# A change to a kernel

A Trainium2 kernel in Tile for eight cores. Each change is traced through the code before it is run; then its result is given, and at the end why.

## The inputs

From the reference program:

~~~python
kernel_name = 'mk_xattn_ffn_d1_seqx_r4_1f0990'
~~~

The reference program's inputs, by name, type and shape, before any split over the cores:

~~~text
x: bfloat16 [16, 256, 512]
ctx_2048: bfloat16 [16, 256, 512]
L0_xattn_Wq: bfloat16 [512, 512]
L0_xattn_bq: bfloat16 [512]
L0_xattn_Wk: bfloat16 [512, 512]
L0_xattn_bk: bfloat16 [512]
L0_xattn_Wv: bfloat16 [512, 512]
L0_xattn_bv: bfloat16 [512]
L0_xattn_Wo: bfloat16 [512, 512]
L0_xattn_bo: bfloat16 [512]
L0_ffn_gate_weight: bfloat16 [8, 512]
L0_ffn_gate_up_weights: bfloat16 [8, 704, 512]
L0_ffn_down_weights: bfloat16 [8, 512, 352]
L0_ffn_shared_gate_up: bfloat16 [1408, 512]
L0_ffn_shared_down: bfloat16 [512, 704]
~~~

## The kernel

This version passes the check below. Parts that the changes do not touch are left out, as marked.

~~~python
import concourse.bass as bass
import concourse.tile as tile
from concourse import mybir
from concourse.masks import make_identity
BF = mybir.dt.bfloat16
F32 = mybir.dt.float32
U32 = mybir.dt.uint32
ALU = mybir.AluOpType
ACTF = mybir.ActivationFunctionType
AX = mybir.AxisListType
R8 = ("core_a", "core_b", "hbm")
GROUPS = [list(range(8))]
NEG = -1.0e30
CAP = 128
NS = 8 * CAP
def input_shard_spec():
    return {
        "x": (R8, None, None),
        "ctx_2048": (R8, None, None),
        "L0_ffn_gate_up_weights": (R8, None, None),
        "L0_ffn_down_weights": (R8, None, None),
        "L0_ffn_shared_gate_up": (R8, None),
        "L0_ffn_shared_down": (R8, None),
    }
def kernel(tc, ins, outs):
    nc = tc.nc
    out = outs[0]
    D = 512
    x_d = ins["x"][:, :, :].rearrange("a s d -> (a s) d").rearrange("(t p) d -> p t d", p=128)
    c_d = ins["ctx_2048"][:, :, :].rearrange("a s d -> (a s) d").rearrange("(t p) d -> p t d", p=128)
    xs = [nc.dram_tensor("xs_scratch%d" % b, [NS, D], BF) for b in range(2)]
    ys = [nc.dram_tensor("ys_scratch%d" % b, [NS, D], BF) for b in range(2)]
    from contextlib import ExitStack
    with ExitStack() as es:
        const = es.enter_context(tc.sbuf_pool(name="const", bufs=1))
        wts = es.enter_context(tc.sbuf_pool(name="wts", bufs=1))
        sml = es.enter_context(tc.sbuf_pool(name="sml", bufs=2))
        psp = es.enter_context(tc.psum_pool(name="ps", bufs=2))
        work_cm = tc.sbuf_pool(name="work", bufs=2)
        work = work_cm.__enter__()
        early_cm = tc.sbuf_pool(name="early", bufs=1)
        early = early_cm.__enter__()
        big_cm = tc.psum_pool(name="psbig", bufs=1)
        bigp = big_cm.__enter__()
        ones = const.tile([128, 128], BF, name="ones")
        nc.vector.memset(ones[:], 1.0)
        ident = const.tile([128, 128], BF, name="ident")
        make_identity(nc, ident[:])
        ctx_sb = wts.tile([128, 4, D], BF, name="ctx_sb", tag="cx")
        x_sb = wts.tile([128, 4, D], BF, name="x_sb", tag="xx")
        wn = {n: early.tile([128, 4, D], BF, name="wn_" + n, tag="wn", bufs=3) for n in "kqvo"}
        dn_w = early.tile([128, 4, D], BF, name="dn_n", tag="wn", bufs=3)
        dn_n = dn_w[:].rearrange("p a b -> p (a b)")[:, 0:4 * 352].rearrange("p (c f) -> p c f", c=4)
        wsrc = {n: ins["L0_xattn_W" + n][:, :].rearrange("(c p) d -> p c d", p=128) for n in "kvqo"}
        gu_n = wts.tile([128, 6, D], BF, name="gu_n", tag="gs")
        sgu_n = early.tile([128, 2, D], BF, name="sgu_n")
        sd_n = early.tile([64, 704], BF, name="sd_n")
        gw_n = early.tile([8, D], BF, name="gw_n")
        brow = early.tile([128, 3, D], BF, name="brow")
        bo_bc = early.tile([128, D], BF, name="bo_bc")
# ... lines 61 to 79 left out
        nc.sync.dma_start(out=wn["o"][:], in_=wsrc["o"])
        nc.sync.dma_start(out=dn_n, in_=ins["L0_ffn_down_weights"][0, :, :].rearrange("(c p) f -> p c f", p=128))
        mhalf = const.tile([128, 2], F32, name="mhalf")
        nc.vector.memset(mhalf[:], -0.5)
        sel = const.tile([128, 4, 2, 16], BF, name="sel")
        nc.vector.memset(sel[:], 0.0)
        nc.gpsimd.affine_select(out=sel[:], in_=sel[:], pattern=[[0, 4], [-1, 2], [0, 16]],
                                compare_op=ALU.not_equal, fill=1.0, base=0, channel_multiplier=1)
        mneg = const.tile([128, 8, 2, 16], BF, name="mneg")
        nc.vector.memset(mneg[:], NEG)
        nc.gpsimd.affine_select(out=mneg[:], in_=mneg[:], pattern=[[0, 8], [-1, 2], [0, 16]],
                                compare_op=ALU.not_equal, fill=0.0, base=0, channel_multiplier=1)
        zrow = early.tile([128, D], BF, name="zrow")
        nc.vector.memset(zrow[:], 0.0)
        econst = const.tile([128, 2, 8], F32, name="econst")
        nc.vector.memset(econst[:], 2.718281828459045)
        upper = const.tile([128, 128], BF, name="upper")
        iota8 = const.tile([128, 8], F32, name="iota8")
        ebase = const.tile([128, 8], F32, name="ebase")
        def late_consts():
            nc.gpsimd.affine_select(out=upper[:], in_=ones[:], pattern=[[1, 128]],
                                    compare_op=ALU.is_gt, fill=0.0, base=0, channel_multiplier=-1)
            nc.gpsimd.iota(iota128[:], pattern=[[1, 128]], base=0, channel_multiplier=0, allow_small_or_imprecise_dtypes=True)
            nc.gpsimd.iota(iota8[:], pattern=[[1, 8]], base=0, channel_multiplier=0, allow_small_or_imprecise_dtypes=True)
            nc.gpsimd.iota(ebase[:], pattern=[[CAP, 8]], base=0, channel_multiplier=0, allow_small_or_imprecise_dtypes=True)
        flip = [0]
        def evac(o, i):
            flip[0] ^= 1
            if flip[0]:
                nc.vector.tensor_copy(o, i)
            else:
                nc.scalar.copy(o, i)
        def ln_stats(src, nm):
            st = sml.tile([128, 2, 6], F32, name="st" + nm)
            mv = sml.tile([128, 2, 2], F32, name="mv" + nm)
            rs = sml.tile([128, 2], F32, name="rs" + nm)
            for t in range(2):
                nc.vector.bn_stats(st[:, t], src[:, t])
            for t in range(2):
                nc.vector.bn_aggr(mv[:, t], st[:, t])
            nc.vector.tensor_scalar(out=rs[:], in0=mv[:, :, 1], scalar1=1e-5, scalar2=None, op0=ALU.add)
            nc.gpsimd.tensor_tensor(out=rs[:], in0=rs[:], in1=mhalf[:], op=ALU.pow)
            return mv, rs
        def ln_norm(dst, src, mr):
            mv, rs = mr
            for t in range(2):
                nc.vector.tensor_scalar(out=dst[:, t], in0=src[:, t], scalar1=mv[:, t, 0:1], scalar2=rs[:, t:t + 1],
                                        op0=ALU.subtract, op1=ALU.mult)
        def tok_T(src, dst, b):
            tp = psp.tile([128, 4, 2, 128], BF, name="tp", tag="tp")
            for t in range(2):
                for c in range(4):
                    nc.tensor.transpose(tp[:, c, t, :], src[:, t, c * 128:(c + 1) * 128], ident[:])
            return tp
        def w_T(src, dst, act=False):
            for c2 in range(2):
                tp = psp.tile([128, 2, 4, 128], BF, name="tp", tag="tp")
                for c in range(2):
                    for r in range(4):
                        nc.tensor.transpose(tp[:, c, r, :], src[:, r, (c2 * 2 + c) * 128:(c2 * 2 + c + 1) * 128], ident[:])
                (nc.vector.tensor_copy if act is None or (c2 and not act) else nc.scalar.copy)(dst[:, c2 * 2:c2 * 2 + 2, :], tp[:].rearrange("p c r k -> p c (r k)"))
        ctxT = early.tile([128, 4, D], BF, name="ctxT")
        ctxV = {}
        wT = {n: early.tile([128, 4, D], BF, name="wT_" + n, tag="wT", bufs=3) for n in "kqvo"}
        xnT = early.tile([128, 4, D], BF, name="xnT")
        KT = early.tile([128, 4, D], BF, name="KT")
        QT = early.tile([128, 4, D], BF, name="QT")
        V2 = early.tile([128, 4, D], BF, name="V2")
        x1 = wts.tile([128, 4, D], F32, name="x1")
        xn = early.tile([128, 4, D], BF, name="xn")
        def project(n, lhs, bias_idx):
            p = psp.tile([128, D], F32, name="mm", tag="mm")
            for c in range(4):
                nc.tensor.matmul(p[:], lhsT=lhs(c), rhs=wT[n][:, c, :], start=(c == 0), stop=(c == 3 and bias_idx is None))
            if bias_idx is not None:
                nc.tensor.matmul(p[:], lhsT=ones[:], rhs=brow[:, bias_idx, :], start=False, stop=True)
            return p
        def do_K(t):
            p = project("k", lambda c: ctxT[:, c, t * 128:(t + 1) * 128], 0)
            s = work.tile([128, D], BF, name="k_sb", tag="pj", bufs=3)
            nc.scalar.copy(s[:], p[:])
            nc.vector.transpose(KT[:, t, :].rearrange("p (q h) -> p h q", h=16), s[:])
        def do_Q(t):
            p = project("q", lambda c: xnT[:, c, t * 128:(t + 1) * 128], 2)
            s = work.tile([128, D], BF, name="q_sb", tag="pj", bufs=3)
            nc.scalar.copy(s[:], p[:])
            nc.vector.transpose(QT[:, t, :].rearrange("p (q h) -> p h q", h=16), s[:])
        def do_V(t):
            return do_V2(t, do_V1(t))
        def do_V1(t):
            p = project("v", lambda c: ctxV[t // 2][:, c, (t % 2) * 128:(t % 2 + 1) * 128], 1)
            s = work.tile([128, D], BF, name="v_sb", tag="vsb", bufs=2)
            nc.scalar.copy(s[:], p[:])
            return s
        def do_V2(t, s):
            vt = work.tile([128, D], BF, name="vt", tag="pj", bufs=3)
            nc.vector.transpose(vt[:], s[:])
            nc.vector.transpose(V2[:, t, :], vt[:].rearrange("p (g b s) -> p b s g", g=16, s=2))
        def ctx_T(b):
            tp = tok_T(ctx_sb[:, 2 * b:2 * b + 2], None, b)
            nc.vector.tensor_copy(ctxT[:, :, b * 256:(b + 1) * 256], tp[:].rearrange("p c t k -> p c (t k)"))
            ctxV[b] = early.tile([128, 4, 256], BF, name="ctxV", tag="ctxV", bufs=2)
            for t in range(2):
                nc.scalar.copy(ctxV[b][:, :, t * 128:(t + 1) * 128].rearrange("p c (g j e) -> p c g j e", j=4, g=4),
                               tp[:, :, t, :].rearrange("p c (j g e) -> p c g j e", j=4, g=4))
        def xn_T(b):
            tp = tok_T(xn[:, 2 * b:2 * b + 2], None, b)
            nc.scalar.copy(xnT[:, :, b * 256:(b + 1) * 256], tp[:].rearrange("p c t k -> p c (t k)"))
        S = bigp.tile([128, 4, 2, 256], F32, name="big", tag="big", bufs=1)
        def scores(b):
            for j in range(4):
                nc.tensor.matmul(S[:, j, b, :], lhsT=sel[:].rearrange("p c s h -> p (c s h)"),
                                 rhs=mneg[:].rearrange("p b s g -> p (b s g)"), start=True, stop=False, skip_group_check=True)
            for tt in range(2):
                t = b * 2 + tt
                for i in range(4):
                    for c in range(4):
                        for j in range(4):
                            o = (8 * c + 2 * i) * 16
                            nc.tensor.matmul(S[32 * c:32 * c + 32, j, b, tt * 128 + i * 32: tt * 128 + i * 32 + 32],
                                             lhsT=QT[32 * j:32 * j + 32, t, o:o + 32], rhs=KT[32 * j:32 * j + 32, t, o:o + 32],
                                             start=False, stop=True, skip_group_check=True,
                                             tile_position=(32 * j, 32 * c))
        def softmax_a(b):
            Sv = S[:, :, b, :].rearrange("p j (b k) -> p j b k", k=32)
            mx = sml.tile([128, 4, 8], F32, name="mx")
            nc.vector.tensor_reduce(out=mx[:], in_=Sv, axis=AX.X, op=ALU.max)
            nc.vector.tensor_tensor(out=Sv, in0=Sv, in1=mx[:].unsqueeze(3).to_broadcast([128, 4, 8, 32]), op=ALU.subtract)
            ex = work.tile([128, 4, 8, 32], BF, name="ex", bufs=2)
            nc.scalar.activation(ex[:], Sv, ACTF.Exp)
            return ex
        def softmax_b(ex):
            sm = sml.tile([128, 4, 8], F32, name="sm")
            nc.vector.tensor_reduce(out=sm[:], in_=ex[:], axis=AX.X, op=ALU.add)
            nc.vector.reciprocal(sm[:], sm[:])
            nc.vector.tensor_tensor(out=ex[:], in0=ex[:], in1=sm[:].unsqueeze(3).to_broadcast([128, 4, 8, 32]), op=ALU.mult)
        def softmax_c(ex):
            wt_ = work.tile([128, 4, 8, 32], BF, name="wgtT", bufs=1)
            nc.vector.transpose(wt_[:].rearrange("p j b k -> p (j b k)"), ex[:].rearrange("p j b k -> p (j b k)"))
            return wt_
        def av(b, wt_):
            for tt in range(2):
                t = b * 2 + tt
                v2 = V2[:, t, :].rearrange("p (b d) -> p b d", d=32)
                for i in range(4):
                    for j in range(4):
                        for c in range(4):
                            ov = S[32 * j:32 * j + 32, c, b, tt * 128:(tt + 1) * 128].rearrange("p (h e) -> p e h", h=16)
                            nc.tensor.matmul(ov[:, 2 * i:2 * i + 2, :],
                                             lhsT=v2[32 * c:32 * c + 32, j * 4 + i, :],
                                             rhs=wt_[32 * c:32 * c + 32, j, tt * 4 + i, :],
                                             start=True, stop=True, skip_group_check=True,
                                             tile_position=(32 * c, 32 * j))
            osb = work.tile([128, 2, 16, 4, 8], BF, name="osb", bufs=1)
            at = work.tile([128, 2, D], BF, name="at", bufs=1)
            for tt in range(2):
                nc.scalar.copy(osb[:, tt].rearrange("p h c e -> p c h e"),
                                   S[:, :, b, tt * 128:(tt + 1) * 128].rearrange("p c (h e) -> p c h e", h=16))
                nc.vector.transpose(at[:, tt], osb[:, tt].rearrange("p h c e -> p (h c e)"))
            return at
        def at_T(b, at):
            tp = psp.tile([128, 4, 2, 128], BF, name="tp", tag="tp")
            for t in range(2):
                for c in range(4):
                    nc.tensor.transpose(tp[:, c, t, :], at[:, t, c * 128:(c + 1) * 128], ident[:])
            atT = work.tile([128, 4, 2, 128], BF, name="atT", bufs=1)
            nc.scalar.copy(atT[:], tp[:])
            return atT
        def o_proj(b, atT):
            for t in range(2):
                p = project("o", lambda c: atT[:, c, t, :], None)
                nc.vector.tensor_tensor(out=x1[:, 2 * b + t, :], in0=p[:], in1=x1[:, 2 * b + t, :], op=ALU.add)
            return ln_stats(x1[:, 2 * b:2 * b + 2, :], "b")
        def o_norm(b, mr):
            ln_norm(h2[:, 2 * b:2 * b + 2, :], x1[:, 2 * b:2 * b + 2, :], mr)
        def h2_T(b):
            tp = psp.tile([128, 4, 2, 128], BF, name="tp", tag="tp")
            for t in range(2):
                for c in range(4):
                    nc.tensor.transpose(tp[:, c, t, :], h2[:, 2 * b + t, c * 128:(c + 1) * 128], ident[:])
            nc.scalar.copy(h2T[:, :, b * 256:(b + 1) * 256], tp[:].rearrange("p c t k -> p c (t k)"))
        guT = early.tile([128, 4, 704], BF, name="guT")
        dnT = early.tile([128, 3, D], BF, name="dnT")
        sguT = early.tile([128, 4, 176], BF, name="sguT")
        sdT = early.tile([128, 6, 64], BF, name="sdT")
        nc.vector.memset(dnT[0:32, 2, :], 0.0)
        nc.vector.memset(sdT[0:64, 5, :], 0.0)
        gwT = wts.tile([128, 4, 8], BF, name="gwT")
        a_gu = wts.tile([128, 8, 4 * 704], BF, name="a_gu")
        a_dn = wts.tile([128, 8, 3 * D], BF, name="a_dn")
        a_sgu = wts.tile([128, 4, 1408], BF, name="a_sgu")
        a_sd = wts.tile([128, 8, 6 * 64], BF, name="a_sd")
        def sgu_T():
            tp = psp.tile([128, 4, 176], BF, name="tp", tag="tp")
            for c in range(4):
                nc.tensor.transpose(tp[:, c, 0:128], sgu_n[:, 0, c * 128:(c + 1) * 128], ident[:])
                nc.tensor.transpose(tp[:, c, 128:176], sgu_n[0:48, 1, c * 128:(c + 1) * 128], ident[0:48, 0:48])
            nc.scalar.copy(sguT[:], tp[:])
        def gu_T():
            for c in range(4):
                tp = psp.tile([128, 704], BF, name="tp", tag="tp")
                for r in range(6):
                    pr = 128 if r < 5 else 64
                    nc.tensor.transpose(tp[:, r * 128:r * 128 + pr], gu_n[0:pr, r, c * 128:(c + 1) * 128], ident[0:pr, 0:pr])
                nc.scalar.copy(guT[:, c, :], tp[:])
        def dn_T():
            tp = psp.tile([128, 6, 64], BF, name="tp", tag="tp")
            for f in range(6):
                f0 = f * 128 if f < 5 else 576
                nc.tensor.transpose(tp[:, f, :], sd_n[:, f0:f0 + 128], ident[0:64, 0:64])
            nc.scalar.copy(sdT[:, 0:5, :], tp[:, 0:5, :])
            nc.scalar.copy(sdT[64:128, 5, :], tp[64:128, 5, :])
            for f, f0 in enumerate((0, 128, 224)):
                tp = psp.tile([128, 4, 128], BF, name="tp", tag="tp")
                for c in range(4):
                    nc.tensor.transpose(tp[:, c, :], dn_n[:, c, f0:f0 + 128], ident[:])
                tpv = tp[:].rearrange("p c k -> p (c k)")
                if f < 2:
                    nc.scalar.copy(dnT[:, f, :], tpv)
                else:
                    nc.scalar.copy(dnT[32:64, f, :], tpv[32:64])
                    nc.scalar.copy(dnT[64:128, f, :], tpv[64:128])
            tp = psp.tile([128, 4, 8], BF, name="tp", tag="tp")
            for c in range(4):
                nc.tensor.transpose(tp[:, c, :], gw_n[:, c * 128:(c + 1) * 128], ident[0:8, 0:8])
            nc.scalar.copy(gwT[:], tp[:])
        Mall = wts.tile([128, 4, 8], BF, name="Mall")
        idx_s = wts.tile([128, 8], U32, name="idx_s")
        idx_g = wts.tile([128, 8], U32, name="idx_g")
        wgt2 = wts.tile([128, 4, 2], F32, name="wgt2")
        lgs = wts.tile([128, 4, 8], F32, name="lgs")
        m8s = wts.tile([128, 4, 8], F32, name="m8s")
        okm = wts.tile([128, 4, 2], F32, name="okm")
        ohall = wts.tile([128, 4, 2, 8], F32, name="ohall")
        nmax = wts.tile([1, 2], F32, name="nmax")
        nmaxu = wts.tile([1, 1], U32, name="nmaxu")
        cntu = wts.tile([1, 2, 8], U32, name="cntu")
        rkl = wts.tile([128, 2, 2], F32, name="rkl")
        m6 = wts.tile([128, 2, 2], F32, name="m6")
        iota128 = wts.tile([128, 128], BF, name="iota128")
        last_dve = {}
        scat = [[], []]
        SYNC = mybir.DependencyInfo(mybir.DependencyClass.Sync, mybir.DependencyReason.DATA)
        def gating(b):
            ts_ = (2 * b, 2 * b + 1)
            lp = psp.tile([128, 2, 8], F32, name="mm", tag="mm")
            for k, t in enumerate(ts_):
                for c in range(4):
                    nc.tensor.matmul(lp[:, k, :], lhsT=h2T[:, c, t * 128:(t + 1) * 128], rhs=gwT[:, c, :], start=(c == 0), stop=(c == 3))
            lg = lgs[:, 2 * b:2 * b + 2, :]
            nc.vector.tensor_copy(lg, lp[:])
            ix = sml.tile([128, 2, 8], U32, name="ix")
            for k, t in enumerate(ts_):
                nc.vector.max(m8s[:, t, :], lgs[:, t, :])
            for k, t in enumerate(ts_):
                nc.vector.max_index(ix[:, k, :], m8s[:, t, :], lgs[:, t, :])
            ixf = sml.tile([128, 2, 2], F32, name="ixf")
            nc.vector.tensor_copy(ixf[:], ix[:, :, 0:2])
            oh = ohall[:, 2 * b:2 * b + 2]
            nc.vector.tensor_tensor(out=oh, in0=iota8[:].unsqueeze(1).unsqueeze(1).to_broadcast([128, 2, 2, 8]),
                                    in1=ixf[:].unsqueeze(3).to_broadcast([128, 2, 2, 8]), op=ALU.is_equal)
            nc.vector.tensor_tensor(out=Mall[:, 2 * b:2 * b + 2, :], in0=oh[:, :, 0, :], in1=oh[:, :, 1, :], op=ALU.add)
            return ixf
        def gating2(b, ixf):
            ts_ = (2 * b, 2 * b + 1)
            oh = ohall[:, 2 * b:2 * b + 2]
            rp = psp.tile([128, 3, 8], F32, name="mm", tag="mm")
            nc.tensor.matmul(rp[:, 0, :], lhsT=upper[:], rhs=Mall[:, 2 * b, :], start=True, stop=True)
            nc.tensor.matmul(rp[:, 1, :], lhsT=ones[:], rhs=Mall[:, 2 * b, :], start=True, stop=False)
            nc.tensor.matmul(rp[:, 1, :], lhsT=upper[:], rhs=Mall[:, 2 * b + 1, :], start=False, stop=True)
            nc.tensor.matmul(rp[:, 2, :], lhsT=ones[:], rhs=Mall[:, 2 * b, :], start=True, stop=False)
            nc.tensor.matmul(rp[:, 2, :], lhsT=ones[:], rhs=Mall[:, 2 * b + 1, :], start=False, stop=True)
            rk = sml.tile([128, 2, 8], F32, name="rk")
            nc.vector.tensor_tensor(out=rk[:], in0=rp[:, 0:2], in1=ebase[:].unsqueeze(1).to_broadcast([128, 2, 8]), op=ALU.add)
            if b == 1:
                nc.vector.tensor_scalar(out=m6[:], in0=ixf[:], scalar1=6.0, scalar2=None, op0=ALU.is_lt)
                nc.vector.tensor_tensor(out=rkl[:], in0=rk[:, :, 6:8], in1=ebase[:, 6:8].unsqueeze(1).to_broadcast([128, 2, 2]), op=ALU.subtract)
            cnt = sml.tile([1, 8], F32, name="cnt")
            nc.scalar.copy(cnt[:], rp[0:1, 2, :])
            pr = sml.tile([128, 2, 2, 8], F32, name="pr")
            nc.vector.tensor_tensor(out=pr[:], in0=oh, in1=rk[:].unsqueeze(2).to_broadcast([128, 2, 2, 8]), op=ALU.mult)
            sl = sml.tile([128, 2, 2], F32, name="sl")
            nc.vector.tensor_reduce(out=sl[:], in_=pr[:], axis=AX.X, op=ALU.add)
            r_ = sml.tile([128, 2, 2], F32, name="r_")
            nc.vector.scalar_tensor_tensor(out=r_[:], in0=ixf[:], scalar=-float(CAP), in1=sl[:], op0=ALU.mult, op1=ALU.add)
            ok = okm[:, 2 * b:2 * b + 2, :]
            nc.vector.tensor_scalar(out=ok, in0=r_[:], scalar1=float(CAP), scalar2=None, op0=ALU.is_lt)
            gi = idx_g[:, 4 * b:4 * b + 4].rearrange("p (k a) -> p k a", a=2)
            if b == 0:
                nc.vector.tensor_tensor(out=gi, in0=sl[:], in1=ok, op=ALU.mult)
            else:
                okg = sml.tile([128, 2, 2], F32, name="okg")
                nc.vector.tensor_tensor(out=okg[:], in0=ok, in1=m6[:], op=ALU.mult)
                nc.vector.tensor_tensor(out=gi, in0=sl[:], in1=okg[:], op=ALU.mult)
            ov = sml.tile([128, 2, 2], F32, name="ov")
            nc.vector.tensor_scalar(out=ov[:], in0=r_[:], scalar1=float(CAP), scalar2=100000.0, op0=ALU.is_ge, op1=ALU.mult)
            nc.vector.tensor_tensor(out=idx_s[:, 4 * b:4 * b + 4].rearrange("p (k a) -> p k a", a=2), in0=sl[:], in1=ov[:], op=ALU.add)
            for k, t in enumerate(ts_):
                for a in range(2):
                    col = 2 * t + a
                    sc = nc.gpsimd.indirect_dma_start(out=xs[b][:, :], out_offset=bass.IndirectOffsetOnAxis(ap=idx_s[:, col:col + 1], axis=0),
                                                      in_=h2[:, t, :], in_offset=None, bounds_check=NS - 1, oob_is_err=False)
                    tc.add_manual_dep(sc.ins, zf[b].ins.name, SYNC, reason="zero rows first")
                    for p_ in scat[b]:
                        tc.declare_no_dep(sc.ins, p_.ins, reason="slots are distinct rows")
                    scat[b].append(sc)
            nc.vector.tensor_scalar(out=cntu[:, b, :], in0=cnt[:], scalar1=16.0, scalar2=float(CAP), op0=ALU.max, op1=ALU.min)
            nc.vector.tensor_reduce(out=nmax[:, b:b + 1], in_=cnt[:], axis=AX.X, op=ALU.max)
            if b == 1:
                nc.vector.tensor_tensor(out=nmaxu[:], in0=nmax[:, 0:1], in1=nmax[:, 1:2], op=ALU.max)
        def gate_w(b, ee):
            ts2 = slice(2 * b, 2 * b + 2)
            wr = choice_weights_b(ee)
            nc.vector.tensor_tensor(out=wgt2[:, ts2], in0=wr[:], in1=okm[:, ts2], op=ALU.mult)
        def one_hot():
            w4 = sml.tile([128, 2, 2, 2], F32, name="w4")
            nc.vector.tensor_tensor(out=w4[:], in0=ohall[:, 2:4, :, 6:8], in1=wgt2[:, 2:4].unsqueeze(3).to_broadcast([128, 2, 2, 2]), op=ALU.mult)
            wl = sml.tile([128, 2, 2], F32, name="wl")
            nc.vector.tensor_tensor(out=wl[:], in0=w4[:, :, 0], in1=w4[:, :, 1], op=ALU.add)
            nc.vector.tensor_tensor(out=wgt2[:, 2:4], in0=wgt2[:, 2:4], in1=m6[:], op=ALU.mult)
            P = late.tile([128, 2, 2, 128], BF, name="P")
            for t in range(2):
                for q in range(2):
                    nc.vector.tensor_scalar(out=P[:, t, q], in0=iota128[:], scalar1=rkl[:, t, q:q + 1], scalar2=wl[:, t, q:q + 1],
                                            op0=ALU.is_equal, op1=ALU.mult)
            tp = psp.tile([128, 2, 2, 128], BF, name="tp", tag="tp")
            for t in range(2):
                for q in range(2):
                    nc.tensor.transpose(tp[:, t, q], P[:, t, q], ident[:])
            PT = late.tile([128, 2, 2, 128], BF, name="PT")
            nc.vector.tensor_copy(PT[:], tp[:])
            return PT
        def choice_weights_a(b, nm="ee"):
            ts2 = slice(2 * b, 2 * b + 2)
            ee = sml.tile([128, 2, 8], F32, name=nm)
            nc.vector.tensor_tensor(out=ee[:], in0=m8s[:, ts2], in1=m8s[:, ts2, 0:1].to_broadcast([128, 2, 8]), op=ALU.subtract)
            nc.gpsimd.tensor_tensor(out=ee[:], in0=econst[:], in1=ee[:], op=ALU.pow)
            return ee
        def choice_weights_b(ee):
            es_ = sml.tile([128, 2], F32, name="es")
            wr = sml.tile([128, 2, 2], F32, name="wr")
            nc.vector.tensor_reduce(out=es_[:], in_=ee[:], axis=AX.X, op=ALU.add)
            nc.vector.reciprocal(es_[:], es_[:])
            nc.vector.tensor_tensor(out=wr[:], in0=ee[:, :, 0:2], in1=es_[:].unsqueeze(2).to_broadcast([128, 2, 2]), op=ALU.mult)
            return wr
        def overflow(b):
            ts2 = slice(2 * b, 2 * b + 2)
            wr = choice_weights_b(choice_weights_a(b, "eeo"))
            no = sml.tile([128, 2, 2], F32, name="no")
            nc.vector.tensor_scalar(out=no[:], in0=okm[:, ts2], scalar1=-1.0, scalar2=1.0, op0=ALU.mult, op1=ALU.add)
            nc.vector.tensor_tensor(out=no[:], in0=no[:], in1=wr[:], op=ALU.mult)
            w8 = sml.tile([128, 2, 2, 8], F32, name="w8")
            nc.vector.tensor_tensor(out=w8[:], in0=ohall[:, ts2], in1=no[:].unsqueeze(3).to_broadcast([128, 2, 2, 8]), op=ALU.mult)
            cw = sml.tile([128, 2, 8], F32, name="cw")
            nc.vector.tensor_tensor(out=cw[:], in0=w8[:, :, 0], in1=w8[:, :, 1], op=ALU.add)
            for e in range(8):
                ad = sml.tile([128, 3, 256], BF, name="ad")
                for i, f0 in enumerate((0, 128, 224)):
                    p = psp.tile([128, 2, 256], F32, name="mm", tag="mm")
                    for k in range(2):
                        for c in range(4):
                            nc.tensor.matmul(p[:, k, :], lhsT=a_gu[:, e, c * 704 + 352 * k + f0:c * 704 + 352 * k + f0 + 128],
                                             rhs=h2T[:, c, b * 256:(b + 1) * 256], start=(c == 0), stop=(c == 3))
                    sg = sml.tile([128, 256], BF, name="sg", tag="sg", bufs=3)
                    nc.scalar.activation(sg[:], p[:, 0, :], ACTF.Silu)
                    nc.vector.tensor_tensor(out=ad[:, i, :], in0=p[:, 1, :], in1=sg[:], op=ALU.mult)
                for k in range(2):
                    pd = psp.tile([128, D], F32, name="mm", tag="mm")
                    for i in range(3):
                        nc.tensor.matmul(pd[:], lhsT=ad[:, i, k * 128:(k + 1) * 128], rhs=a_dn[:, e, i * D:(i + 1) * D],
                                         start=(i == 0), stop=(i == 2))
                    t = 2 * b + k
                    nc.vector.scalar_tensor_tensor(out=x1[:, t, :], in0=pd[:], scalar=cw[:, k, e:e + 1], in1=x1[:, t, :],
                                                   op0=ALU.mult, op1=ALU.add)
        sch = (0, 128, 256, 384, 512, 576)
        def shared_gu(b, i0=0, i1=6):
            for i, f0 in enumerate(sch):
                if not i0 <= i < i1:
                    continue
                p = psp.tile([128, 2, 256], F32, name="mm", tag="mm")
                for k in range(2):
                    for c in range(4):
                        nc.tensor.matmul(p[:, k, :], lhsT=a_sgu[:, c, 704 * k + f0:704 * k + f0 + 128],
                                         rhs=h2T[:, c, b * 256:(b + 1) * 256], start=(c == 0), stop=(c == 3))
                sg = sml.tile([128, 256], BF, name="sg", tag="sg", bufs=3)
                nc.scalar.activation(sg[:], p[:, 0, :], ACTF.Silu)
                nc.vector.tensor_tensor(out=sact[:, i, b * 256:(b + 1) * 256], in0=p[:, 1, :], in1=sg[:], op=ALU.mult)
        def load_xg(b):
            xg = late.tile([128, 8, D], BF, name="xg", tag="xg", bufs=1)
            for g in range(2):
                ld = nc.sync.dma_start(out=xg[:, 4 * g:4 * g + 4, :], in_=xs[b][g * 512:(g + 1) * 512, :].rearrange("(n p) d -> p n d", p=128))
                for p_ in scat[b]:
                    tc.add_manual_dep(ld.ins, p_.ins.name, SYNC, reason="all rows are in place")
            return xg
        def xg_T(xg, xgT, pair):
            tp = psp.tile([128, 4, 2, 128], BF, name="tp", tag="tp")
            for k in range(2):
                for c in range(4):
                    nc.tensor.transpose(tp[:, c, k, :], xg[:, 2 * pair + k, c * 128:(c + 1) * 128], ident[:])
            evac(xgT[:, :, pair * 256:(pair + 1) * 256], tp[:].rearrange("p c t k -> p c (t k)"))
        def slot_shapes(b):
            _, n = nc.values_load_multi_w_load_instructions(cntu[0:1, b, :], engines=[EV.PE], min_val=16, max_val=CAP,
                                                            skip_runtime_bounds_check_because="counts are clamped to 16..CAP")
            sr = [nc.tensor.shape_register(8 * b + e) for e in range(8)]
            for e in range(8):
                nc.tensor.move_shape([sr[e]], [[(1, n[e])]])
            return sr
        def routed_gu(pair, xgT, sr):
            for i, f0 in enumerate((0, 128, 224)):
                p = gup[(pair * 3 + i) % 2]
                for k in range(2):
                    for q in range(2):
                        e = 2 * pair + q
                        for c in range(4):
                            nc.tensor.matmul(p[:, k, q, :].shape_from_register(sr[e]),
                                             lhsT=a_gu[:, e, c * 704 + 352 * k + f0:c * 704 + 352 * k + f0 + 128],
                                             rhs=xgT[:, c, e * CAP:(e + 1) * CAP].shape_from_register(sr[e]), start=(c == 0), stop=(c == 3))
                sg = sml.tile([128, 256], BF, name="sg", tag="sg", bufs=3)
                nc.scalar.activation(sg[:], p[:, 0].rearrange("p q n -> p (q n)"), ACTF.Silu)
                nc.vector.tensor_tensor(out=actR[:, i, pair * 256:(pair + 1) * 256], in0=p[:, 1].rearrange("p q n -> p (q n)"), in1=sg[:], op=ALU.mult)
        def routed_down(b, pair, keep=False):
            yt = late.tile([128, 2, D], BF, name="yt", tag="yt", bufs=3)
            for q in range(2):
                e = 2 * pair + q
                pd = psp.tile([128, D], F32, name="mm", tag="mm") if keep else psf.tile([128, D], F32, name="pd", tag="pd")
                for i in range(3):
                    nc.tensor.matmul(pd[:], lhsT=actR[:, i, e * CAP:(e + 1) * CAP], rhs=a_dn[:, e, i * D:(i + 1) * D],
                                     start=(i == 0), stop=(i == 2))
                (nc.vector.tensor_copy if q else nc.scalar.copy)(yt[:, q, :], pd[:])
            if keep:
                return yt
            nc.sync.dma_start(out=ys[b][pair * 256:(pair + 1) * 256, :].rearrange("(m p) d -> p m d", p=128), in_=yt[:])
        def gathers(b):
            gt = [late.tile([128, D], BF, name="gt%d" % k, tag="gt%d" % k, bufs=1) for k in range(4)]
            for k in range(4):
                nc.gpsimd.indirect_dma_start(out=gt[k][:], out_offset=None, in_=ys[b][:, :],
                                             in_offset=bass.IndirectOffsetOnAxis(ap=idx_g[:, 4 * b + k:4 * b + k + 1], axis=0),
                                             bounds_check=NS - 1, oob_is_err=False)
            return gt
        def shared_down(b, last=False):
            pds = []
            for k in range(2):
                t = 2 * b + k
                pd = psf.tile([128, D], F32, name="pd", tag="pd")
                for i in range(6):
                    nc.tensor.matmul(pd[:], lhsT=sact[:, i, t * 128:(t + 1) * 128], rhs=a_sd[:, :, i * 64:(i + 1) * 64],
                                     start=(i == 0), stop=(i == 5 and not last))
                if not last:
                    nc.vector.tensor_tensor(out=x1[:, t, :], in0=pd[:], in1=x1[:, t, :], op=ALU.add)
                pds.append(pd)
            return pds
        def combine(b, gt, pds=None):
            for k in range(2):
                t = 2 * b + k
                for a in range(2):
                    o = ob[t][:] if a and pds is None else x1[:, t, :]
                    nc.vector.scalar_tensor_tensor(out=o, in0=gt[2 * k + a][:], scalar=wgt2[:, t, a:a + 1], in1=x1[:, t, :], op0=ALU.mult, op1=ALU.add)
            if pds is not None:
                for k in range(2):
                    t = 2 * b + k
                    nc.vector.tensor_tensor(out=ob[t][:], in0=pds[k][:], in1=x1[:, t, :], op=ALU.add)
        EV = mybir.EngineType
        with tc.manual_schedule(engines={EV.DVE, EV.Activation, EV.PE, EV.Pool, EV.SP}), \
                tc.collective(replica_groups=GROUPS, shared_outs=[a_sgu[:], a_gu[:], a_sd[:], a_dn[:]], sems=4) as cc:
            warm = psp.tile([128, D], F32, name="mm", tag="mm")
            for k in range(22):
                nc.tensor.matmul(warm[:, 0:128], lhsT=ones[:], rhs=ones[:], start=True, stop=True)
            ctx_T(0)
            for k in range(6):
                nc.tensor.matmul(warm[:, 0:128], lhsT=ones[:], rhs=ones[:], start=True, stop=True)
            mr = ln_stats(x_sb[:, 0:2], "a")
            w_T(wn["k"], wT["k"])
            ln_norm(xn[:, 0:2], x_sb[:, 0:2], mr)
            do_K(0)
            do_K(1)
            xn_T(0)
            w_T(wn["q"], wT["q"])
            late_consts()
            ctx_T(1)
            mr = ln_stats(x_sb[:, 2:4], "a")
            do_Q(0)
            do_Q(1)
            ln_norm(xn[:, 2:4], x_sb[:, 2:4], mr)
            w_T(wn["v"], wT["v"])
            scores(0)
            xn_T(1)
            sv0 = do_V1(0)
            ex0 = softmax_a(0)
            sv1 = do_V1(1)
            do_V2(0, sv0)
            softmax_b(ex0)
            wt0 = softmax_c(ex0)
            sgu_T()
            i0 = cc.remote_dma_broadcast_einops(a_sgu[:], sguT[:], remote_sem=cc.sems[0], repeat="R p c f -> S p c (R f)")
            gu_T()
            i1 = cc.remote_dma_broadcast_einops(a_gu[:], guT[:].rearrange("p c f -> p (c f)"), remote_sem=cc.sems[1], repeat="R p f -> S p R f")
            do_V2(1, sv1)
            do_K(2)
            do_K(3)
            at0 = av(0, wt0)
            for t in range(4):
                nc.gpsimd.tensor_tensor(out=x1[:, t, :], in0=x_sb[:, t, :], in1=bo_bc[:], op=ALU.add)
            do_Q(2)
            do_Q(3)
            atT0 = at_T(0, at0)
            w_T(wn["o"], wT["o"], act=None)
            dn_T()
            i2 = cc.remote_dma_broadcast_einops(a_dn[:], dnT[:].rearrange("p c f -> p (c f)"), remote_sem=cc.sems[2], repeat="R p f -> S p R f")
            i3 = cc.remote_dma_broadcast_einops(a_sd[:], sdT[:].rearrange("p c f -> p (c f)"), remote_sem=cc.sems[3], repeat="R p f -> S p R f")
            cc.wait_inc(cc.sems[0], i0, acquire=[a_sgu[:]])
            cc.wait_inc(cc.sems[1], i1, acquire=[a_gu[:]])
            cc.wait_inc(cc.sems[2], i2, acquire=[a_dn[:]])
            cc.wait_inc(cc.sems[3], i3, acquire=[a_sd[:]])
            mr0 = o_proj(0, atT0)
            scores(1)
            h2 = wts.tile([128, 4, D], BF, name="h2", tag="xx")
            h2T = wts.tile([128, 4, D], BF, name="h2T", tag="cx")
            sact = wts.tile([128, 6, D], BF, name="sact", tag="gs")
            zf = []
            for b in range(2):
                zf.append(nc.sync.dma_start(out=xs[b][:, :].rearrange("(n p) d -> p n d", p=128), in_=zrow[:].unsqueeze(1).to_broadcast([128, NS // 128, D])))
            sv2 = do_V1(2)
            o_norm(0, mr0)
            h2_T(0)
            ex1 = softmax_a(1)
            sv3 = do_V1(3)
            ixf0 = gating(0)
            gating2(0, ixf0)
            shared_gu(0, 0, 1)
            do_V2(2, sv2)
            shared_gu(0, 1, 2)
            do_V2(3, sv3)
            shared_gu(0, 2, 3)
            softmax_b(ex1)
            shared_gu(0, 3, 4)
            wt1 = softmax_c(ex1)
            at1 = av(1, wt1)
            shared_gu(0, 4, 6)
            atT1 = at_T(1, at1)
            mr1 = o_proj(1, atT1)
            big_cm.__exit__(None, None, None)
            early_cm.__exit__(None, None, None)
            work_cm.__exit__(None, None, None)
            late = es.enter_context(tc.tile_pool(name="late", bufs=1, reuse_waits="tile"))
            psf = es.enter_context(tc.tile_pool(name="psffn", bufs=2, space=bass.MemoryType.PSUM, reuse_waits="tile"))
            actR = late.tile([128, 3, NS], BF, name="actR")
            ob = [late.tile([128, D], BF, name="ob%d" % t) for t in range(4)]
            every = [late.tile([128, 8, D], BF, name="every%d" % t, tag="every%d" % t) for t in range(4)]
            o_d = out[:, :, :].rearrange("a s d -> (a s) d").rearrange("(r t p) d -> p r t d", r=8, p=128)
            gup = [psf.tile([128, 2, 2, 128], F32, name="gu%d" % k, tag="gu%d" % k, bufs=1) for k in range(2)]
            for k in range(2):
                nc.vector.memset(gup[k][:], 0.0)
            xg0 = load_xg(0)
            xgT0 = late.tile([128, 4, NS], BF, name="xgT", tag="xgT", bufs=2)
            xg_T(xg0, xgT0, 0)
            xg_T(xg0, xgT0, 1)
            sr0 = slot_shapes(0)
            o_norm(1, mr1)
            h2_T(1)
            routed_gu(0, xgT0, sr0)
            ixf1 = gating(1)
            xg_T(xg0, xgT0, 2)
            gating2(1, ixf1)
            routed_gu(1, xgT0, sr0)
            ee0 = choice_weights_a(0)
            ee1 = choice_weights_a(1)
            routed_down(0, 0)
            xg_T(xg0, xgT0, 3)
        n_big = nc.values_load(nmaxu[0:1, 0:1], min_val=0, max_val=256,
                               skip_runtime_bounds_check_because="a batch has 256 tokens, so no count is larger")
# ... lines 650 to 655 left out
        routed_down(0, 2)
        routed_down(0, 3)
        gt0 = gathers(0)
        xg1 = load_xg(1)
        sr1 = slot_shapes(1)
        shared_down(0)
        gate_w(0, ee0)
        gate_w(1, ee1)
        PT = one_hot()
        shared_gu(1)
        with tc.collective(replica_groups=GROUPS, shared_outs=[e[:] for e in every], sems=4) as cc:
            def send(t):
                inc = cc.remote_dma_broadcast_einops(every[t][:], ob[t][:], remote_sem=cc.sems[t], repeat="R p f -> S p R f")
                cc.wait_inc(cc.sems[t], inc, acquire=[every[t][:]])
                nc.sync.dma_start(out=o_d[:, :, t, :], in_=every[t][:])
            combine(0, gt0)
            send(0)
            send(1)
            xgT1 = late.tile([128, 4, NS], BF, name="xgT", tag="xgT", bufs=2)
            for k in range(4):
                xg_T(xg1, xgT1, k)
                routed_gu(k, xgT1, sr1)
                if k:
                    routed_down(1, k - 1)
            gt1 = gathers(1)
            pds = shared_down(1, last=True)
            ys_l = routed_down(1, 3, keep=True)
            for q in range(2):
                for k in range(2):
# ... lines 685 to 689 left out
~~~

## The check

Each version is built for the chip and then run in the instruction-level simulator with its race detector on. The run must end, and the outputs must be finite and agree with the reference within bounds. A version can fail by a data race, a semaphore race, a deadlock, NaN or inf, wrong values, a read of memory that it has not written, or a refusal by the build. The simulator fills memory that was never written with NaN and refuses most reads of bytes that still belong to an earlier tile. Tile gives a tile its slot at its first write; tiles of one tag take their slots in the order in which the code first writes them, while other ready work may be reordered; a deadlock over slots is found when the kernel is built. The race detector takes semaphore waits and drains, with what follows from them, as order. Queue order serves between TensorE's matmuls and transposes, except in the row-tile case below; on another engine it does not order a compute instruction's write after an earlier compute instruction's read, whatever the distance. It also counts as data races, when nothing orders them, two engines on one PSUM bank and 32-partition quadrant, reads included; two matmuls from different row tiles of one tiling mode into one bank and quadrant; and two Pool instructions in which different Q7 cores both read or both write the same 16 partitions, the cores being counted from each operand's start partition. A wait on an engine's compute instruction covers its earlier compute instructions. Most reads of SBUF or PSUM bytes last written under another tensor's name are refused, padding included.

## Change 1, to the kernel above

~~~diff
--- before.py
+++ after.py
@@ -109,7 +109,7 @@
                 nc.vector.tensor_copy(o, i)
             else:
                 nc.scalar.copy(o, i)
-        def ln_stats(src, nm):
+        def ln_stats(src, nm, power=True):
             st = sml.tile([128, 2, 6], F32, name="st" + nm)
             mv = sml.tile([128, 2, 2], F32, name="mv" + nm)
             rs = sml.tile([128, 2], F32, name="rs" + nm)
@@ -118,8 +118,11 @@
             for t in range(2):
                 nc.vector.bn_aggr(mv[:, t], st[:, t])
             nc.vector.tensor_scalar(out=rs[:], in0=mv[:, :, 1], scalar1=1e-5, scalar2=None, op0=ALU.add)
+            if power:
+                ln_pow(rs)
+            return mv, rs
+        def ln_pow(rs):
             nc.gpsimd.tensor_tensor(out=rs[:], in0=rs[:], in1=mhalf[:], op=ALU.pow)
-            return mv, rs
         def ln_norm(dst, src, mr):
             mv, rs = mr
             for t in range(2):
@@ -139,14 +142,16 @@
                         nc.tensor.transpose(tp[:, c, r, :], src[:, r, (c2 * 2 + c) * 128:(c2 * 2 + c + 1) * 128], ident[:])
                 (nc.vector.tensor_copy if act is None or (c2 and not act) else nc.scalar.copy)(dst[:, c2 * 2:c2 * 2 + 2, :], tp[:].rearrange("p c r k -> p c (r k)"))
         ctxT = early.tile([128, 4, D], BF, name="ctxT")
-        ctxV = {}
-        wT = {n: early.tile([128, 4, D], BF, name="wT_" + n, tag="wT", bufs=3) for n in "kqvo"}
+        xn = early.tile([128, 4, D], BF, name="xn")
         xnT = early.tile([128, 4, D], BF, name="xnT")
+        ctxV = {b: early.tile([128, 4, 256], BF, name="ctxV", tag="ctxV", bufs=2) for b in range(2)}
+        guT = early.tile([128, 4, 704], BF, name="guT")
+        sguT = early.tile([128, 4, 176], BF, name="sguT")
         KT = early.tile([128, 4, D], BF, name="KT")
         QT = early.tile([128, 4, D], BF, name="QT")
         V2 = early.tile([128, 4, D], BF, name="V2")
+        wT = {n: early.tile([128, 4, D], BF, name="wT_" + n, tag="wT", bufs=3) for n in "kqvo"}
         x1 = wts.tile([128, 4, D], F32, name="x1")
-        xn = early.tile([128, 4, D], BF, name="xn")
         def project(n, lhs, bias_idx):
             p = psp.tile([128, D], F32, name="mm", tag="mm")
             for c in range(4):
@@ -178,7 +183,6 @@
         def ctx_T(b):
             tp = tok_T(ctx_sb[:, 2 * b:2 * b + 2], None, b)
             nc.vector.tensor_copy(ctxT[:, :, b * 256:(b + 1) * 256], tp[:].rearrange("p c t k -> p c (t k)"))
-            ctxV[b] = early.tile([128, 4, 256], BF, name="ctxV", tag="ctxV", bufs=2)
             for t in range(2):
                 nc.scalar.copy(ctxV[b][:, :, t * 128:(t + 1) * 128].rearrange("p c (g j e) -> p c g j e", j=4, g=4),
                                tp[:, :, t, :].rearrange("p c (j g e) -> p c g j e", j=4, g=4))
@@ -205,7 +209,7 @@
             mx = sml.tile([128, 4, 8], F32, name="mx")
             nc.vector.tensor_reduce(out=mx[:], in_=Sv, axis=AX.X, op=ALU.max)
             nc.vector.tensor_tensor(out=Sv, in0=Sv, in1=mx[:].unsqueeze(3).to_broadcast([128, 4, 8, 32]), op=ALU.subtract)
-            ex = work.tile([128, 4, 8, 32], BF, name="ex", bufs=2)
+            ex = work.tile([128, 4, 8, 32], BF, name="ex", bufs=1)
             nc.scalar.activation(ex[:], Sv, ACTF.Exp)
             return ex
         def softmax_b(ex):
@@ -249,7 +253,7 @@
             for t in range(2):
                 p = project("o", lambda c: atT[:, c, t, :], None)
                 nc.vector.tensor_tensor(out=x1[:, 2 * b + t, :], in0=p[:], in1=x1[:, 2 * b + t, :], op=ALU.add)
-            return ln_stats(x1[:, 2 * b:2 * b + 2, :], "b")
+            return ln_stats(x1[:, 2 * b:2 * b + 2, :], "b", power=(b == 0))
         def o_norm(b, mr):
             ln_norm(h2[:, 2 * b:2 * b + 2, :], x1[:, 2 * b:2 * b + 2, :], mr)
         def h2_T(b):
@@ -258,11 +262,8 @@
                 for c in range(4):
                     nc.tensor.transpose(tp[:, c, t, :], h2[:, 2 * b + t, c * 128:(c + 1) * 128], ident[:])
             nc.scalar.copy(h2T[:, :, b * 256:(b + 1) * 256], tp[:].rearrange("p c t k -> p c (t k)"))
-        guT = early.tile([128, 4, 704], BF, name="guT")
-        dnT = early.tile([128, 3, D], BF, name="dnT")
-        sguT = early.tile([128, 4, 176], BF, name="sguT")
-        sdT = early.tile([128, 6, 64], BF, name="sdT")
-        nc.vector.memset(dnT[0:32, 2, :], 0.0)
+        dnT = wts.tile([128, 3, D], BF, name="dnT")
+        sdT = wts.tile([128, 6, 64], BF, name="sdT")
         nc.vector.memset(sdT[0:64, 5, :], 0.0)
         gwT = wts.tile([128, 4, 8], BF, name="gwT")
         a_gu = wts.tile([128, 8, 4 * 704], BF, name="a_gu")
@@ -275,6 +276,11 @@
                 nc.tensor.transpose(tp[:, c, 0:128], sgu_n[:, 0, c * 128:(c + 1) * 128], ident[:])
                 nc.tensor.transpose(tp[:, c, 128:176], sgu_n[0:48, 1, c * 128:(c + 1) * 128], ident[0:48, 0:48])
             nc.scalar.copy(sguT[:], tp[:])
+        def gw_T():
+            tp = psp.tile([128, 4, 8], BF, name="tp", tag="tp")
+            for c in range(4):
+                nc.tensor.transpose(tp[:, c, :], gw_n[:, c * 128:(c + 1) * 128], ident[0:8, 0:8])
+            nc.scalar.copy(gwT[:], tp[:])
         def gu_T():
             for c in range(4):
                 tp = psp.tile([128, 704], BF, name="tp", tag="tp")
@@ -299,10 +305,6 @@
                 else:
                     nc.scalar.copy(dnT[32:64, f, :], tpv[32:64])
                     nc.scalar.copy(dnT[64:128, f, :], tpv[64:128])
-            tp = psp.tile([128, 4, 8], BF, name="tp", tag="tp")
-            for c in range(4):
-                nc.tensor.transpose(tp[:, c, :], gw_n[:, c * 128:(c + 1) * 128], ident[0:8, 0:8])
-            nc.scalar.copy(gwT[:], tp[:])
         Mall = wts.tile([128, 4, 8], BF, name="Mall")
         idx_s = wts.tile([128, 8], U32, name="idx_s")
         idx_g = wts.tile([128, 8], U32, name="idx_g")
@@ -433,7 +435,7 @@
             cw = sml.tile([128, 2, 8], F32, name="cw")
             nc.vector.tensor_tensor(out=cw[:], in0=w8[:, :, 0], in1=w8[:, :, 1], op=ALU.add)
             for e in range(8):
-                ad = sml.tile([128, 3, 256], BF, name="ad")
+                ad = sml.tile([128, 3, 256], BF, name="ad", bufs=1)
                 for i, f0 in enumerate((0, 128, 224)):
                     p = psp.tile([128, 2, 256], F32, name="mm", tag="mm")
                     for k in range(2):
@@ -466,11 +468,13 @@
                 nc.vector.tensor_tensor(out=sact[:, i, b * 256:(b + 1) * 256], in0=p[:, 1, :], in1=sg[:], op=ALU.mult)
         def load_xg(b):
             xg = late.tile([128, 8, D], BF, name="xg", tag="xg", bufs=1)
+            lds = []
             for g in range(2):
                 ld = nc.sync.dma_start(out=xg[:, 4 * g:4 * g + 4, :], in_=xs[b][g * 512:(g + 1) * 512, :].rearrange("(n p) d -> p n d", p=128))
+                lds.append(ld)
                 for p_ in scat[b]:
                     tc.add_manual_dep(ld.ins, p_.ins.name, SYNC, reason="all rows are in place")
-            return xg
+            return xg, lds
         def xg_T(xg, xgT, pair):
             tp = psp.tile([128, 4, 2, 128], BF, name="tp", tag="tp")
             for k in range(2):
@@ -569,27 +573,23 @@
             do_V2(0, sv0)
             softmax_b(ex0)
             wt0 = softmax_c(ex0)
+            gw_T()
             sgu_T()
             i0 = cc.remote_dma_broadcast_einops(a_sgu[:], sguT[:], remote_sem=cc.sems[0], repeat="R p c f -> S p c (R f)")
             gu_T()
             i1 = cc.remote_dma_broadcast_einops(a_gu[:], guT[:].rearrange("p c f -> p (c f)"), remote_sem=cc.sems[1], repeat="R p f -> S p R f")
+            cc.wait_inc(cc.sems[0], i0, acquire=[a_sgu[:]])
+            cc.wait_inc(cc.sems[1], i1, acquire=[a_gu[:]])
             do_V2(1, sv1)
             do_K(2)
+            w_T(wn["o"], wT["o"])
             do_K(3)
             at0 = av(0, wt0)
             for t in range(4):
                 nc.gpsimd.tensor_tensor(out=x1[:, t, :], in0=x_sb[:, t, :], in1=bo_bc[:], op=ALU.add)
             do_Q(2)
+            atT0 = at_T(0, at0)
             do_Q(3)
-            atT0 = at_T(0, at0)
-            w_T(wn["o"], wT["o"], act=None)
-            dn_T()
-            i2 = cc.remote_dma_broadcast_einops(a_dn[:], dnT[:].rearrange("p c f -> p (c f)"), remote_sem=cc.sems[2], repeat="R p f -> S p R f")
-            i3 = cc.remote_dma_broadcast_einops(a_sd[:], sdT[:].rearrange("p c f -> p (c f)"), remote_sem=cc.sems[3], repeat="R p f -> S p R f")
-            cc.wait_inc(cc.sems[0], i0, acquire=[a_sgu[:]])
-            cc.wait_inc(cc.sems[1], i1, acquire=[a_gu[:]])
-            cc.wait_inc(cc.sems[2], i2, acquire=[a_dn[:]])
-            cc.wait_inc(cc.sems[3], i3, acquire=[a_sd[:]])
             mr0 = o_proj(0, atT0)
             scores(1)
             h2 = wts.tile([128, 4, D], BF, name="h2", tag="xx")
@@ -599,37 +599,48 @@
             for b in range(2):
                 zf.append(nc.sync.dma_start(out=xs[b][:, :].rearrange("(n p) d -> p n d", p=128), in_=zrow[:].unsqueeze(1).to_broadcast([128, NS // 128, D])))
             sv2 = do_V1(2)
+            ex1 = softmax_a(1)
             o_norm(0, mr0)
             h2_T(0)
-            ex1 = softmax_a(1)
             sv3 = do_V1(3)
             ixf0 = gating(0)
             gating2(0, ixf0)
+            dn_T()
+            do_V2(2, sv2)
+            do_V2(3, sv3)
             shared_gu(0, 0, 1)
-            do_V2(2, sv2)
+            softmax_b(ex1)
             shared_gu(0, 1, 2)
-            do_V2(3, sv3)
+            wt1 = softmax_c(ex1)
             shared_gu(0, 2, 3)
-            softmax_b(ex1)
-            shared_gu(0, 3, 4)
-            wt1 = softmax_c(ex1)
             at1 = av(1, wt1)
-            shared_gu(0, 4, 6)
+            shared_gu(0, 3, 5)
             atT1 = at_T(1, at1)
+            shared_gu(0, 5, 6)
             mr1 = o_proj(1, atT1)
             big_cm.__exit__(None, None, None)
             early_cm.__exit__(None, None, None)
             work_cm.__exit__(None, None, None)
             late = es.enter_context(tc.tile_pool(name="late", bufs=1, reuse_waits="tile"))
             psf = es.enter_context(tc.tile_pool(name="psffn", bufs=2, space=bass.MemoryType.PSUM, reuse_waits="tile"))
+            every = [None] * 4
+            for t in range(2):
+                every[t] = late.tile([128, 8, D], BF, name="every%d" % t)
+            ob = [late.tile([128, D], BF, name="ob%d" % t) for t in range(4)]
+            xg0, lds = load_xg(0)
+            z = nc.gpsimd.memset(dnT[0:32, 2, :], 0.0)
+            for ld in lds:
+                tc.add_manual_dep(z.ins, ld.ins.name, SYNC, reason="the rows come before the weights of the down projections")
+            i2 = cc.remote_dma_broadcast_einops(a_dn[:], dnT[:].rearrange("p c f -> p (c f)"), remote_sem=cc.sems[2], repeat="R p f -> S p R f")
+            i3 = cc.remote_dma_broadcast_einops(a_sd[:], sdT[:].rearrange("p c f -> p (c f)"), remote_sem=cc.sems[3], repeat="R p f -> S p R f")
+            cc.wait_inc(cc.sems[2], i2, acquire=[a_dn[:]])
+            cc.wait_inc(cc.sems[3], i3, acquire=[a_sd[:]])
+            ln_pow(mr1[1])
             actR = late.tile([128, 3, NS], BF, name="actR")
-            ob = [late.tile([128, D], BF, name="ob%d" % t) for t in range(4)]
-            every = [late.tile([128, 8, D], BF, name="every%d" % t, tag="every%d" % t) for t in range(4)]
             o_d = out[:, :, :].rearrange("a s d -> (a s) d").rearrange("(r t p) d -> p r t d", r=8, p=128)
             gup = [psf.tile([128, 2, 2, 128], F32, name="gu%d" % k, tag="gu%d" % k, bufs=1) for k in range(2)]
             for k in range(2):
-                nc.vector.memset(gup[k][:], 0.0)
-            xg0 = load_xg(0)
+                nc.scalar.mul(gup[k][:].rearrange("p a b c -> p (a b c)"), x1[:, 0, :], 0.0)
             xgT0 = late.tile([128, 4, NS], BF, name="xgT", tag="xgT", bufs=2)
             xg_T(xg0, xgT0, 0)
             xg_T(xg0, xgT0, 1)
@@ -656,12 +667,14 @@
         routed_down(0, 2)
         routed_down(0, 3)
         gt0 = gathers(0)
-        xg1 = load_xg(1)
+        xg1, _ = load_xg(1)
         sr1 = slot_shapes(1)
         shared_down(0)
         gate_w(0, ee0)
         gate_w(1, ee1)
         PT = one_hot()
+        for t in (2, 3):
+            every[t] = late.tile([128, 8, D], BF, name="every%d" % t)
         shared_gu(1)
         with tc.collective(replica_groups=GROUPS, shared_outs=[e[:] for e in every], sems=4) as cc:
             def send(t):
~~~

### Trace

1. Hunks, in order.
- `ln_stats` gains `power=True`; the Pool `pow` on `rs` moves into `ln_pow`.
- In `early`, `xn`, `ctxV`, `guT`, `sguT` and `wT` are declared in another order, with `ctxV` made up front.
- `ex` goes to bufs=1.
- `o_proj(1)` leaves out the power.
- `dnT` and `sdT` move to `wts`; the DVE memset of `dnT[0:32, 2, :]` goes.
- `gw_T` is split from `dn_T`.
- `ad` goes to bufs=1.
- `load_xg` returns its loads too.
- `gw_T()` comes before `sgu_T()`; the waits on sems 0 and 1 move up.
- `w_T(wn["o"], wT["o"])` moves between `do_K(2)` and `do_K(3)`, now with `act=False`; `at_T(0)` goes before `do_Q(3)`.
- `dn_T` goes after `gating2(0)`; softmax, V2 and `shared_gu` pieces are reordered.
- In the late part, `every0/1` come first, then xg, a Pool memset `z`, the broadcasts i2 and i3 with their waits, and `ln_pow(mr1[1])`.
- `gup` is zeroed by `nc.scalar.mul`.
- `every2/3` are made after `one_hot`.

2. `ln_pow`: is `rs` read raw anywhere? Batches "a" and `o_proj(0)` keep the power. For b=1 only `o_norm(1, mr1)` reads `rs`, and it is coded after `ln_pow(mr1[1])`. Tag rsb has bufs=2 and two tiles, so mr1 is not overwritten. Closed by that order and Tile's dependency.

3. Space. `wts` gains 3072+768 = 3840 bytes and `early` loses 3840; `work` loses 2048 for ex and `sml` 1536 for ad. The first phase therefore shrinks by 3584 bytes. `early` is 69888 and `work` 15360, together 85248. `late` holds every 32768, ob 4096, actR 6144, xg 8192, xgT 16384, yt 6144, gt 4096, P and PT 2048, together 79872. The late phase is therefore no larger than the first, on the printed tiles. Space closes.

4. `ctxV` as a dict of two tiles under bufs=2: `ctx_T(0)` and `ctx_T(1)` write them, and slots come at first write. Nothing changes for `do_V1`, which reads `ctxV[t // 2]`.

5. `ex` with bufs=1: ex1's first write is the Exp in `softmax_a(1)`. The last reader of ex0 is the DVE transpose in `softmax_c(ex0)`, far earlier on DVE. No cycle. For `ad`, the next expert's DVE write waits for the previous expert's down matmuls, which stand earlier on PE and need only earlier work. The call of `overflow` is left out; its own body shows no cycle.

6. The moved `w_T(wn["o"], wT["o"])`. Tag wT has three slots: k, q and v, with o the fourth tile. At the new place `do_K(3)`, `do_Q(2)`, `do_Q(3)` and `do_V1(2)`, `do_V1(3)` still follow, so no slot is free. wT_o must take k's slot, which is released only by `do_K(3)`, coded later. Is that a deadlock?
PE queue: 8 transposes into tp slot A, 8 into slot B, then the five matmuls of `do_K(3)`. Slots A and B were last used by `gu_T` c=2 and c=3, whose ACT copies stand earlier on ACT. `do_K(3)` needs an mm slot: the order is do_V1(0), do_V1(1), do_K(2), do_K(3), so it takes do_V1(1)'s slot, freed by the earlier `nc.scalar.copy` of sv1.
ACT queue: copy of k_sb for t=2, first half of wT_o (c2=0), copy of k_sb for t=3. DVE: KT transpose for t=2, second half of wT_o (c2=1), KT transpose for t=3.
ACT and DVE block until the PE matmuls of `do_K(3)` end, and those wait on neither. PE next meets `av(0)`, after the release. So the wait resolves, provided that a first write may wait for a reader coded later. The early DMA into `wn["o"]` does just that: it is coded before `w_T(wn["k"])` reads the slot it reuses. No cycle.

7. `at_T(0)` before `do_Q(3)`: its tp slot is A or B, freed by the ACT copy of wT_o's first half or the DVE copy of its second. `do_Q(3)` needs xnT, wT q and an mm slot. `o_proj(0)` reads wT_o after both halves. Closed.

8. Waits on sems 0 and 1 ahead of the Pool adds into x1. A core sends i0 and i1 before it waits, and those sends read only sguT and guT. No peer's i0 or i1 needs x1, so whichever engine holds the wait, no cycle across cores follows. Each semaphore keeps one increment source and one wait.

9. `gw_T`: gw_n's load is in lines left out; the tile is dependency-tracked and the transposes have the same operands as before. gwT is written before `gating(0)`.

10. Second half. `softmax_a(1)` after `scores(1)` and `do_V1(2)`: ACT does the sv2 copy, Exp, h2T copy, sv3 copy; DVE does softmax_a, then o_norm(0). o_norm(0) waits for Pool's pow, which follows the x1 adds; none depends on Exp. vsb has two slots; sv0 and sv1 were consumed by `do_V2(0)` and `do_V2(1)`. `do_V2(2)` and `do_V2(3)` precede `av(1)`. The ranges 0-1, 1-2, 2-3, 3-5, 5-6 cover all six chunks of sact.

11. `dn_T` later: dn_n and sd_n are in `early`, still open. Who writes dnT fully? f=0 and f=1 whole, f=2 partitions 32:64 and 64:128 by ACT, and 0:32 by `z`. i2 comes after `z`. sdT 0:5 comes from ACT, its chunk 5 from the DVE memset on 0:64 and ACT on 64:128. Every byte is written before i2 and i3 read it.

12. `z` on Pool: SBUF memset, legal. It waits for `lds`, which wait for `scat[0]`, issued earlier on Pool, and for early or work tiles under xg, whose readers all stand earlier. Could Pool's block hold up anything those need? Everything before the pool exits, `o_proj(1)` included, needs no Pool instruction after `z`. i2, i3 and their waits then need only the same progress on each peer. `ln_pow`, `o_norm(1)` and `gating(1)` follow. PE's `routed_down(0, 0)` waits for a_dn, after that. No cycle.
Pool-core conflicts: `z`, `ln_pow` and the later pow all start at partition 0, so each core keeps its own partitions.

13. `nc.scalar.mul(gup[k] ..., x1[:, 0, :], 0.0)`: 2·2·128 = 512 against 512, fp32 into one PSUM bank. The Trainium skill's PSUM page allows ScalarE to write 4-byte dtypes there. x1[:, 0] holds the finite o_proj(0) sum, so the product is ±0 and Silu over unwritten columns stays finite. The banks came from S, last read by the ACT osb copies of av(1); pool reuse waits order any other S accessor. Later matmuls on the bank are ordered by Tile's bank tracking.

14. `every`: tag dropped, name kept. Do the tiles share a slot by variable name? `ob` is built the same way, with four tiles under bufs=1, so names likely keep them apart. `every2/3` exist before `shared_outs` lists them, and all cores run the same code, so addresses agree. `xg1, _` matches the new return.

15. Weighing. No unordered access, missing write or cycle was found. The riskiest new access is the first write of wT_o ahead of `do_K(3)`; it is closed by PE reaching the `do_K(3)` matmuls without ACT or DVE. Second is the Pool chain through `z`, closed by `lds` needing only earlier work. The forecast is a pass, with some doubt left for the builder's treatment of that slot wait.

Verdict before the run: it passes the check (chance of passing: 77 in 100).

### Result

The version passed the check.

## Why change 1 passed

A near version read memory that it had not written, or went out of bounds:

~~~text
concourse.bass_interp.WorkerFailure: Worker process crashed during simulation: 1 (exit code 1), 2 (exit code 1), 3 (exit code 1), 4 (exit code 1), 5 (exit code 1), 7 (exit code 1)
Worker 1 raised RuntimeError: Attempt to read data for sbuf tensor gwT_191 (id: 46) accessed memory that's uninitialized
(The other workers' errors are in this exception's `raised`, and on stderr.)
~~~

From that version to this one:

~~~diff
--- before.py
+++ after.py
@@ -277,4 +277,9 @@
                 nc.tensor.transpose(tp[:, c, 128:176], sgu_n[0:48, 1, c * 128:(c + 1) * 128], ident[0:48, 0:48])
             nc.scalar.copy(sguT[:], tp[:])
+        def gw_T():
+            tp = psp.tile([128, 4, 8], BF, name="tp", tag="tp")
+            for c in range(4):
+                nc.tensor.transpose(tp[:, c, :], gw_n[:, c * 128:(c + 1) * 128], ident[0:8, 0:8])
+            nc.scalar.copy(gwT[:], tp[:])
         def gu_T():
             for c in range(4):
@@ -301,8 +306,4 @@
                     nc.scalar.copy(dnT[32:64, f, :], tpv[32:64])
                     nc.scalar.copy(dnT[64:128, f, :], tpv[64:128])
-            tp = psp.tile([128, 4, 8], BF, name="tp", tag="tp")
-            for c in range(4):
-                nc.tensor.transpose(tp[:, c, :], gw_n[:, c * 128:(c + 1) * 128], ident[0:8, 0:8])
-            nc.scalar.copy(gwT[:], tp[:])
         Mall = wts.tile([128, 4, 8], BF, name="Mall")
         idx_s = wts.tile([128, 8], U32, name="idx_s")
@@ -573,8 +574,11 @@
             softmax_b(ex0)
             wt0 = softmax_c(ex0)
+            gw_T()
             sgu_T()
             i0 = cc.remote_dma_broadcast_einops(a_sgu[:], sguT[:], remote_sem=cc.sems[0], repeat="R p c f -> S p c (R f)")
             gu_T()
             i1 = cc.remote_dma_broadcast_einops(a_gu[:], guT[:].rearrange("p c f -> p (c f)"), remote_sem=cc.sems[1], repeat="R p f -> S p R f")
+            cc.wait_inc(cc.sems[0], i0, acquire=[a_sgu[:]])
+            cc.wait_inc(cc.sems[1], i1, acquire=[a_gu[:]])
             do_V2(1, sv1)
             do_K(2)
@@ -630,6 +634,4 @@
             i2 = cc.remote_dma_broadcast_einops(a_dn[:], dnT[:].rearrange("p c f -> p (c f)"), remote_sem=cc.sems[2], repeat="R p f -> S p R f")
             i3 = cc.remote_dma_broadcast_einops(a_sd[:], sdT[:].rearrange("p c f -> p (c f)"), remote_sem=cc.sems[3], repeat="R p f -> S p R f")
-            cc.wait_inc(cc.sems[0], i0, acquire=[a_sgu[:]])
-            cc.wait_inc(cc.sems[1], i1, acquire=[a_gu[:]])
             cc.wait_inc(cc.sems[2], i2, acquire=[a_dn[:]])
             cc.wait_inc(cc.sems[3], i3, acquire=[a_sd[:]])
~~~

The order most easily broken is `gwT` against its first reader, `gating(0)`, whose matmuls take `rhs=gwT[:, c, :]`. `dn_T()` now comes after `gating2(0, ixf0)`. In the near version the only printed write of `gwT`, `nc.scalar.copy(gwT[:], tp[:])`, was the end of `dn_T`, so `gating(0)` read it first. The message names `gwT_191` as uninitialized; of its printed readers, `gating(0)` is the first, and the other, `gating(1)`, comes after `dn_T()`. Here `gw_T()` stands before `sgu_T()`, so the copy precedes the read in code and Tile orders the two. The deciding rule comes from the message and the check: no read of memory never written.

The same diff closes a second gap. A wait declaration by default executes nothing; this core's later reads and writes of the acquired buffers wait for the count. The near version declared `acquire=[a_sgu[:]]` after i3, in the late part, behind every `shared_gu(0, ...)` call that reads `a_sgu`, so nothing printed tied those reads to the arrivals. The run stopped at `gwT`, so that outcome is not run. The `cc.wait_inc` lines for sems 0 and 1 now stand right after i1, ahead of them.

On a chip. No chip run of this version is shown, and a pass in the simulator leaves that open.

The trace in hindsight. The forecast was right. Step 9 decided it: "gwT is written before `gating(0)`". It did not add that `dn_T`, the former writer, now follows that read.
Step 8 is false in "one increment source": eight senders each add to a receiver's semaphore. Its "whichever engine holds the wait" is also wrong, since none does; it missed that the moved lines cover the `a_sgu` reads of `shared_gu(0, ...)`.
The byte totals of step 3 recount correctly for the printed tiles.
Step 6's precedent, the `wn["o"]` load, rests partly on left-out lines, which hold the first loads of that tag. The pass settles its doubt: the builder accepts the early first write of `wT["o"]`. It also settles step 12's chain through `z`.

To carry over. When a helper that writes several tiles is moved later, check each tile's first reader against the new place, and check that every `cc.wait_inc` acquiring a buffer still precedes the first read of that buffer in code.
